# A change to a kernel

A Trainium2 kernel in raw Bass. Each change is traced through the code before it is run; then its result is given, and at the end why.

## The inputs

The reference program's inputs, by name, type and shape:

~~~text
x: float32 [4, 1024, 256]
ctx_1024: float32 [4, 77, 256]
L0_ffn_gate_w: float32 [16, 256]
L0_ffn_gate_b: float32 [16]
L0_ffn_We1: float32 [16, 256, 128]
L0_ffn_be1: float32 [16, 128]
L0_ffn_We2: float32 [16, 128, 256]
L0_ffn_be2: float32 [16, 256]
L0_ffn_We3: float32 [16, 256, 128]
L0_ffn_be3: float32 [16, 128]
L0_ffn_ws1: float32 [256, 256]
L0_ffn_bs1: float32 [256]
L0_ffn_ws2: float32 [256, 256]
L0_ffn_bs2: float32 [256]
L0_ffn_ws3: float32 [256, 256]
L0_ffn_bs3: float32 [256]
~~~

## The kernel

This version passes the check below. Parts that the changes do not touch are left out, as marked.

~~~python
import concourse.bass as bass
from concourse import mybir
ALU = mybir.AluOpType
ACT = mybir.ActivationFunctionType
AX = mybir.AxisListType
F32 = mybir.dt.float32
BF16 = mybir.dt.bfloat16
I32 = mybir.dt.int32
P = 128
QUAD = 32
B, S, D = 4, 1024, 256
CTX = 77
KC = D // P
CH = S // QUAD
W = CH + 1
CUT = 16
PARTS = ((0, CUT), (CUT, 40), (40, CTX))
NT = CTX + QUAD - 1
MASK_CUTS = (72, 36, 12, 0)
MASK_HALF = 36
TILES = B * S // P
TOK = B * S
E = 16
G = 4
I = 128
MS = 2
SLOT_TILES = (2 * TOK + E * (P - 1)) // P
SPARE_TILES = 16
RG = TOK + P
ROW = D + 2
WD = D + 2
XW = D + E
DUMP = 2 * TOK
BIG = 1e30
TINY = 1.2e-38
EPS = 1e-5
ROUND = 1.5 * 2.0 ** 23
GT = 8
EARLY = 6
CONSTS = 9
def build(nc, x, ctx, gate_w, gate_b, we1, be1, we2, be2, we3, be3, ws1, bs1, ws2, bs2, ws3, bs3, out):
    def sb(name, shape, dt=F32):
        return nc.alloc_sbuf_tensor(name, shape, dt)
    def ps(name, shape, dt=F32):
        return nc.alloc_psum_tensor(name, shape, dt)
    def sem(name):
        return nc.alloc_semaphore(name)
    cost_skew = nc.dram_tensor("cost_skew", (P, NT * W), F32, kind="Internal").ap()
    mask_skew = nc.dram_tensor("mask_skew", (P, NT * CH), BF16, kind="Internal").ap()
    slot_rows = nc.dram_tensor("slot_rows", (E * RG + SPARE_TILES * P, ROW), F32, kind="Internal").ap()
    results = nc.dram_tensor("results", (DUMP, D), F32, kind="Internal").ap()
    top = [(nc.sbuf_base + 63) // 64 * 64]
    def size(shape, dt):
        n = 2 if dt is BF16 else 4
        for k in shape[1:]:
            n *= k
        return (n + 31) // 32 * 32
    def place(name, shape, dt=F32, at=None):
        cursor = top if at is None else at
        off = cursor[0]
        cursor[0] = off + size(shape, dt)
        assert cursor[0] <= nc.sbuf_usable_end, (name, cursor[0])
        return nc.alloc_sbuf_tensor_at(name, shape, dt, offset=off)
    ident = place("ident", [P, P])
    identb = place("identb", [P, P], BF16)
    ones = place("ones", [P, QUAD])
    stats = place("stats", [P, CH, 6])
    sm = place("sm", [P, 10, CH])
# ... lines 69 to 77 left out
    w2 = place("w2", [P, E, WD])
    sw1 = place("sw1", [P, KC, MS * I])
    sw3 = place("sw3", [P, KC, MS * I])
    sw2 = place("sw2", [P, MS, D])
    sb1 = place("sb1", [P, MS])
    sb3 = place("sb3", [P, MS])
    gwT = place("gwT", [P, KC, E])
    gb = place("gb", [P, E])
    fill = place("fill", [P, ROW])
    before = place("before", [P, P], BF16)
    onesb = place("onesb", [P, P], BF16)
    base_e = place("base_e", [P, E], BF16)
    ids = place("ids", [P, TILES])
# ... lines 91 to 98 left out
    bs2_rows = place("bs2_rows", [P, D], BF16)
# ... lines 100 to 102 left out
    R = place("R", [P, NT + 1, W])
    m_at = top[0]
    M = place("M", [P, NT, W])
# ... lines 106 to 108 left out
    F = place("F", [P, NT, W])
    v_at = top[0]
    V = place("V", [P, NT + 1, W], BF16)
# ... lines 112 to 114 left out
    A = place("A", [P, NT + 1, W], BF16)
# ... lines 116 to 163 left out
    stage = place("stage", [P, TILES, ROW], at=cursor)
# ... lines 165 to 167 left out
    silu = place("silu", [P, 2, MS, 512], at=cursor)
# ... lines 169 to 176 left out
    psT = [[ps(f"psT{h}{c}", [P, 4, P]) for c in range(KC)] for h in range(2)]
# ... lines 178 to 192 left out
    psZ = [[psT[1][j][:, :, :].rearrange("p a b -> p (a b)") for j in range(2)], [psC[j][:, :] for j in range(2)]]
    def z_bank(g, j):
        return psZ[0 if g < 2 else 1][j]
    w13f = w13[:, :, :, :].rearrange("p c e i -> p (c e i)")
    w2f = w2[:, :, :].rearrange("p e d -> p (e d)")
    b2f = b2[:, :, :].rearrange("p e d -> p (e d)")
    def live(i, c):
        return not isinstance(i, int) or 0 <= 8 * i + c < SLOT_TILES
    def head(i, c):
        return isinstance(i, int) and 8 * i + c < 0
    def load_expert(eng, regs, i, c):
        eng.reg_load(regs[c % 4], etab[0:1, bass.ds(8 * i + c, 1)])
    def expert(eng, regs, c):
        return eng.snap(regs[c % 4], min_val=0, max_val=(E - 1) * WD)
    LOOPS = (SLOT_TILES - 16) // 8
    def pipeline(eng, step):
        for c in range(-1, 15):
            step(0, c)
        with eng.Fori(1, LOOPS + 1) as i:
            for c in range(7, 15):
                step(i, c)
        for c in range(8 * LOOPS + 15, SLOT_TILES + 3):
            step(0, c)
# ... lines 216 to 266 left out
    x2_turned = sem("x2_turned")
    x2T_ready = sem("x2T_ready")
    shifted = sem("shifted")
    expd = sem("expd")
# ... lines 271 to 294 left out
    h_ready = sem("h_ready")
    silu_ready = sem("silu_ready")
    act_ready = sem("act_ready")
    z_ready = sem("z_ready")
    z_used = sem("z_used")
    x_turned = sem("x_turned")
    xT_copied = sem("xT_copied")
    h_done = sem("h_done")
    w_act = sem("w_act")
    w_dve = sem("w_dve")
    silu_done = sem("silu_done")
    gated = sem("gated")
    y_done = sem("y_done")
    y_read = sem("y_read")
    id_copied = sem("id_copied")
    combined = sem("combined")
    etab_ready = sem("etab_ready")
    shared_small = sem("shared_small")
    tail_in = [sem(f"tail_in{i}") for i in range(4)]
    scattered = sem("scattered")
    split_step = sem("split_step")
    xs_loaded = [sem(f"xs_loaded{i}") for i in range(4)]
    res_out = [sem(f"res_out{i}") for i in range(8)]
    zeros_ready = sem("zeros_ready")
    bs2_loaded = sem("bs2_loaded")
    passed = sem("passed")
    xk_dram = x.rearrange("b (c k) d -> (b c) k d", k=CH)
    xn_dram = x.rearrange("b (t p) d -> p (b t) d", p=P)
    results_in = results.rearrange("(p t w) d -> p t w d", t=TILES, w=2)
    out_nat = out.rearrange("b (t p) d -> p (b t) d", p=P)
    with nc.Block() as block:
        @block.sync
        def _(sp):
# ... lines 328 to 332 left out
            for n in range(0, NT, 16):
                k = min(16, NT - n)
                sp.dma_start(cost_skew[:, n * W:(n + k) * W], zeros[:, 0:k * W]).then_inc(pads_zeroed, 16)
            sp.wait_ge(pads_zeroed, 16 * ((NT + 15) // 16))
            for part, (lo, hi) in enumerate(PARTS):
                sp.wait_ge(cost_ready[part], 1)
                for b in range(B):
                    dst = bass.AP(tensor=cost_skew.tensor, offset=(b * QUAD * NT + lo) * W,
                                  ap=[[(NT + 1) * W, QUAD], [1, (hi - lo) * W]])
                    sp.dma_start(dst, cost[QUAD * b:QUAD * b + QUAD, lo:hi, :].rearrange("p i w -> p (i w)")
                                 ).then_inc(cost_out, 16)
                sp.wait_ge(cost_out, 16 * B * (part + 1))
# ... lines 345 to 358 left out
            sp.dma_start(sw3[:, :, :], ws3.rearrange("(c p) i -> p c i", p=P)).then_inc(shared_small, 16)
            sp.dma_start(sw2[:, :, :], ws2.rearrange("(c p) d -> p c d", p=P)).then_inc(shared_small, 16)
            with nc.allow_non_contiguous_dma(reason="two columns of biases"):
                sp.dma_start(sb1[:, :], bs1.rearrange("(m p) -> p m", p=P)).then_inc(shared_small, 16)
                sp.dma_start(sb3[:, :], bs3.rearrange("(m p) -> p m", p=P)).then_inc(shared_small, 16)
            sp.dma_start(gb[:, :], gate_b.partition_broadcast(P)).then_inc(shared_small, 16)
            sp.dma_start(bs2b[:, :], bs2.partition_broadcast(P)).then_inc(bs2_loaded, 16)
# ... lines 366 to 372 left out
            def read_rows(lo, hi):
                for b in range(B):
                    src = bass.AP(tensor=mask_skew.tensor, offset=(b * QUAD * NT + lo) * CH,
                                  ap=[[(NT + 1) * CH, QUAD], [1, (hi - lo) * CH]])
                    sp.dma_start(maskU[QUAD * b:QUAD * b + QUAD, lo:hi, :].rearrange("p i w -> p (i w)"),
                                 src).then_inc(mask_in, 16)
            for part, lo in enumerate(MASK_CUTS):
# ... lines 380 to 393 left out
            sp.dma_start(b2[:, :, 0:D], be2.partition_broadcast(P)).then_inc(biases_loaded, 16)
            def load_slots(i, u):
                sp.reg_load(sp_row[u], rowtab[0:1, bass.ds(4 * i + u, 1)])
                at = sp.snap(sp_row[u], min_val=0, max_val=E * RG + (SPARE_TILES - 1) * P)
                sp.dma_start(xs[:, u, :], slot_rows[bass.ds(at, P), :]).then_inc(xs_loaded[u], 16)
            def load_later(i, u):
                sp.wait_ge(x_turned, 4 * i + u - 3)
                sp.wait_ge(id_copied, 4 * i + u - 3)
                load_slots(i, u)
            sp.wait_ge(etab_ready, 1)
            sp.wait_ge(spare_filled, 16 * SPARE_TILES)
            sp.wait_ge(filled, 16 * E)
            sp.wait_ge(scattered, 16 * 2 * TILES)
            for u in range(4):
                load_slots(0, u)
            with sp.Fori(1, SLOT_TILES // 4) as i:
                for u in range(4):
                    load_later(i, u)
            for u in range(SLOT_TILES % 4):
                load_later(SLOT_TILES // 4, u)
            for u in range(8):
                sp.wait_ge(res_out[u], 16 * len(range(u, SLOT_TILES, 8)))
            def load_results(g):
                sp.dma_start(back[:, g % 4, :, :, :], results_in[:, 4 * g:4 * g + 4, :, :]).then_inc(tail_in[g % 4], 16)
            for g in range(4):
# ... lines 419 to 426 left out
        def _(pool):
# ... lines 428 to 433 left out
            pool.affine_select(out=ident[:, :], in_=ident[:, :], compare_op=ALU.not_equal, fill=1.0, base=0,
                               pattern=[[-1, P]], channel_multiplier=1).then_inc(const_ready, 1)
            pool.memset(bs2_rows[:, :], 0.0).then_inc(bs2_zeroed, 1)
            pool.memset(onesb[:, :], 1.0).then_inc(pool_step, 1)
            pool.memset(before[:, :], 1.0).then_inc(pool_step, 1)
            pool.memset(low_e[:, :, :], TINY).then_inc(pool_step, 1)
# ... lines 440 to 444 left out
            pool.iota(rev_e[:, :], [[-1, E]], base=E, channel_multiplier=0,
                      allow_small_or_imprecise_dtypes=True).then_inc(const_ready, 1)
            pool.iota(first_row[:, :], [[RG, E]], base=0, channel_multiplier=0,
                      allow_small_or_imprecise_dtypes=True).then_inc(const_ready, 1)
            for n, (lo, each) in enumerate(((0, TOK // (P // 2)), (P // 2, P // (P // 2)))):
                pool.wait_ge(const_ready, 6 + n)
                pool.iota(base_e[lo:lo + P // 2, :], [[each, E]], base=0, channel_multiplier=0,
                          allow_small_or_imprecise_dtypes=True).then_inc(const_ready, 1)
            pool.wait_ge(const_ready, 8)
            pool.iota(ids[:, :], [[2, TILES]], base=0, channel_multiplier=2 * TILES,
                      allow_small_or_imprecise_dtypes=True).then_inc(const_ready, 1)
            pool.memset(fill[:, 0:D], 0.0).then_inc(fill_ready, 1)
            pool.iota(fill[:, D:ROW], [[1, 2]], base=DUMP, channel_multiplier=1,
                      allow_small_or_imprecise_dtypes=True).then_inc(fill_ready, 1)
            pool.wait_ge(ctx_loaded, 16)
            pool.tensor_copy(ctx_rest[:, :, :], ctx_sb[:, :, :])
# ... lines 461 to 481 left out
                if part == 0:
                    ins.then_inc(split_step, 1)
            ins.then_inc(parts_ready, 2)
            pool.wait_ge(mask_turned, 4)
            pool.iota(tile_no[:, :], [[1, SLOT_TILES]], base=0, channel_multiplier=0,
                      allow_small_or_imprecise_dtypes=True).then_inc(tables_ready, 1)
            pool.wait_ge(tables_ready, 1)
            pool.iota(tile_row[:, :], [[P, SLOT_TILES]], base=0, channel_multiplier=1,
                      allow_small_or_imprecise_dtypes=True).then_inc(tables_ready, 1)
            for T in range(TILES):
                pool.wait_ge(routed, T // GT + 1)
                pool.wait_ge(staged, T + 1)
                for w in range(2):
                    pool.indirect_dma_start(
                        out=slot_rows, out_offset=bass.IndirectOffsetOnAxis(ap=slot[:, w, T:T + 1], axis=0),
                        in_=stage[:, T, :], in_offset=None).then_inc(scattered, 16)
            def send(i, u):
                pool.wait_ge(y_read, 8 * i + u + 1)
                pool.sem_inc(passed, 1)
                pool.indirect_dma_start(
                    out=results, out_offset=bass.IndirectOffsetOnAxis(ap=idx[:, u:u + 1], axis=0),
                    in_=ys[:, u, :], in_offset=None, bounds_check=DUMP - 1,
                    oob_is_err=False).then_inc(res_out[u], 16)
            with pool.Fori(0, SLOT_TILES // 8) as i:
                for u in range(8):
                    send(i, u)
            for u in range(SLOT_TILES % 8):
                send(SLOT_TILES // 8, u)
        @block.scalar
        def _(act):
# ... lines 512 to 520 left out
            def copy_turned(n):
                act.wait_ge(turned, n + 1)
                if n >= 2:
                    act.wait_ge(dist_ready, n - 1)
                for c in range(KC):
                    ins = act.activation(xT[:, n % 2, c, :, :], psT[n % 2][c][:, :, :], ACT.Copy)
                ins.then_inc(xT_act, 1)
            def inverse_std(h):
                s = slice(CH // 2 * h, CH // 2 * (h + 1))
                act.wait_ge(var_ready, h + 1)
                act.activation(sm[:, 3, s], sm[:, 2, s], ACT.Ln).then_inc(log_ready, 1)
                act.wait_ge(log_ready, h + 1)
                act.activation(sm[:, 1, s], sm[:, 3, s], ACT.Exp, scale=-0.5).then_inc(std_ready, 1)
            def scaled(n):
                act.wait_ge(dist_ready, n + 1)
                act.wait_ge(norm_ready, n // 4 + 1)
                for k in range(4 * n, 4 * n + 4):
                    ins = act.activation(cost[:, :, 1 + k], psD[n % 2][:, k % 4, 0:CTX], ACT.Identity,
                                         scale=sm[:, 1, k:k + 1], bias=sm[:, 9, k:k + 1])
                ins.then_inc(dist_act, 1)
# ... lines 541 to 593 left out
            act.wait_ge(const_ready, CONSTS)
            act.activation(stage[:, :, D:D + 1], ids[:, :].unsqueeze(2), ACT.Copy).then_inc(ids_staged, 1)
            def turned2(n):
                act.wait_ge(x2_turned, n + 1)
                lo = n % 2 * 2 * P
                act.activation(x2T[:, n // 2, :, lo:lo + 2 * P],
                               psD[0][:, :, :].rearrange("p (c u) t -> p c (u t)", c=KC),
                               ACT.Copy).then_inc(x2T_ready, 1)
            def stage_tile(T):
                act.activation(stage[:, T, 0:D], xk[:, T, 0:D], ACT.Identity, scale=sm[:, 1, T:T + 1],
                               bias=sm[:, 4, T:T + 1]).then_inc(staged, 1)
            def exponentials(g):
                act.wait_ge(shifted, g + 1)
                act.activation(orig[:, GT * g:GT * g + GT, :], t1[:, :, :], ACT.Exp).then_inc(expd, 1)
            def shared_silu_half(g, m):
                act.wait_ge(h_ready, 2 * g + m + 1)
                if g >= 2:
                    act.wait_ge(z_ready, 2 * (g - 1))
                act.activation(silu[:, g % 2, m, :], psT[m][0][:, :, :].rearrange("p a b -> p (a b)"), ACT.Silu,
                               bias=sb1[:, m:m + 1]).then_inc(silu_ready, 1)
            act.wait_ge(shared_small, 96)
            for g in range(TILES // GT):
# ... lines 616 to 662 left out
        def _(pe):
# ... lines 664 to 686 left out
            def warm_up(n):
                for _ in range(n):
                    pe.matmul(psT[1][1][:, :, :].rearrange("p a b -> p (a b)"), onesb[:, :],
                              onesb[:, :].unsqueeze(1).to_broadcast([P, 4, P]), start=True, stop=True)
            def turn(n):
                h = n % 2
                pe.wait_ge(x_loaded[n // 2], 16)
                if n >= 2:
                    pe.wait_ge(xT_act, n - 1)
                for c in range(KC):
                    for k in range(4):
                        mm = pe.transpose(psT[h][c][:, k, :], xc[:, 4 * n + k, c * P:(c + 1) * P], ident[:, :])
                mm.then_inc(turned, 1)
# ... lines 700 to 730 left out
            def turn_nat(n):
                if n >= 2:
                    pe.wait_ge(nat_copied, n - 1)
                for c in range(KC):
                    for k in range(4):
                        mm = pe.transpose(psT[n % 2][c][:, k, :], xk[:, 4 * n + k, c * P:(c + 1) * P], ident[:, :])
                mm.then_inc(nat_turned, 1)
            def gate(n):
                pe.wait_ge(nat_copied, n + 1)
                for k in range(4):
                    for c in range(KC):
                        mm = pe.matmul(psL[:, 4 * n + k, :], xT[:, n % 2, c, k, :], gwT[:, c, :],
                                       start=(c == 0), stop=(c == KC - 1))
                mm.then_inc(x_gated, 1)
# ... lines 745 to 756 left out
            pe.wait_ge(bs2_step, 1)
            pe.matmul(psB, ident[:, :], bs2b[:, :], start=True, stop=False)
            pe.matmul(psB, minus[:, :], bs2_part[:, 0, :], start=False, stop=True).then_inc(bs2_left, 1)
            pe.wait_ge(bs2_step, 2)
            pe.matmul(psB, ident[:, :], bs2b[:, :], start=True, stop=False)
            pe.matmul(psB, minus[:, :], bs2_part[:, 0, :], start=False, stop=False)
            pe.matmul(psB, minus[:, :], bs2_part[:, 1, :], start=False, stop=True).then_inc(bs2_left, 1)
            pe.wait_ge(const_ready, CONSTS)
            pe.wait_ge(nat_copied, 8)
# ... lines 766 to 768 left out
            for q in range(4):
                dst = psT[q // 2][q % 2][0:CTX, :, :].rearrange("p a b -> p (a b)").bitcast(BF16)
                for k in range(8):
                    mm = pe.transpose(dst[:, k * P:(k + 1) * P], maskU[:, :, 8 * q + k], identb[:, :])
                mm.then_inc(mask_turned, 1)
            def gather(T):
                if T % GT == 0:
                    pe.wait_ge(maskT_ready, T // GT + 1)
                    pe.wait_ge(maskT_act, T // GT + 1)
                if T >= 2:
                    pe.wait_ge(x2_ready, T - 1)
                b, j = T // 8, T % 8
                lhs = maskT[:, 32 * b + 4 * j:32 * b + 4 * j + 4, :].rearrange("i p k -> i (p k)")
                for part in range(3):
                    mm = pe.matmul(psC[T % 2][:, 0:XW], lhs, ctx_parts[:, part, b, :], start=(part == 0), stop=(part == 2))
                mm.then_inc(gathered, 1)
            def turn2(n):
                pe.wait_ge(staged, 2 * n + 2)
                if n:
                    pe.wait_ge(x2T_ready, n)
                else:
                    pe.wait_ge(x_gate_ready, 1)
                for u in range(2):
                    for c in range(KC):
                        mm = pe.transpose(psD[0][:, 2 * c + u, :], stage[:, 2 * n + u, c * P:(c + 1) * P], ident[:, :])
                mm.then_inc(x2_turned, 1)
            def ranks(g):
                pe.wait_ge(oh_ready, g + 1)
                out_ = psR[:, GT * g:GT * g + GT, :]
                pe.matmul(out_, before[:, :], ohb[:, GT * g:GT * g + GT, :], start=True, stop=False)
                pe.matmul(out_, onesb[:, :], base_e[:, :].unsqueeze(1).to_broadcast([P, GT, E]), start=False, stop=False)
                if g:
                    pe.matmul(out_, onesb[:, :], prevb[:, g, :].unsqueeze(1).to_broadcast([P, GT, E]),
                              start=False, stop=False)
                for t in range(GT - 1):
                    later = GT - 1 - t
                    mm = pe.matmul(psR[:, GT * g + t + 1:GT * g + GT, :], onesb[:, :],
                                   ohb[:, GT * g + t, :].unsqueeze(1).to_broadcast([P, later, E]),
                                   start=False, stop=(t == GT - 2))
                mm.then_inc(ranked, 1)
            def shared_h(g, m):
                if g == 0:
                    pe.wait_ge(maskT_ready, B)
                    pe.wait_ge(maskT_act, B)
                elif m == 0 or g > 2:
                    pe.wait_ge(act_ready, 2 * g - 1 + m)
                else:
                    pe.wait_ge(z_used, 2 * g)
                for w, ps_ in ((sw1, psT[m][0]), (sw3, psT[m][1])):
                    for c in range(KC):
                        mm = pe.matmul(ps_[:, :, :].rearrange("p a b -> p (a b)"), w[:, c, m * P:(m + 1) * P],
                                       x2T[:, g, c, :], start=(c == 0), stop=(c == KC - 1))
                mm.then_inc(h_ready, 1)
            def shared_z(g):
                pe.wait_ge(act_ready, 2 * g + 2)
                for j in range(2):
                    if g == 2:
                        pe.wait_ge(x2_ready, TILES)
                        pe.wait_ge(fill_rows_ready, 2)
                    elif g > 2:
                        pe.wait_ge(z_used, 2 * (g - 1) + j + 1)
                    for u in range(2):
                        z = z_bank(g, j)[:, u * D:(u + 1) * D]
                        pe.matmul(z, onesb[0:3 * QUAD, :], bs2_rows[0:3 * QUAD, :], start=True, stop=False)
                        for m in range(MS):
                            mm = pe.matmul(z, silu[:, g % 2, m, (2 * j + u) * P:(2 * j + u + 1) * P], sw2[:, m, :],
                                           start=False, stop=(m == MS - 1))
                    mm.then_inc(z_ready, 1)
            pe.wait_ge(parts_ready, 3)
            pe.wait_ge(shared_small, 96)
            pe.wait_ge(bs2_split, 1)
            for T in range(GT + 5):
                gather(T)
            warm_up(6)
            for n in range(4):
                turn2(n)
            ranks(0)
            for T in range(GT + 5, 2 * GT):
                gather(T)
            for g in range(1, TILES // GT):
                n = GT * (g + 1)
                more = n < TILES
                if more:
                    gather(n)
                    gather(n + 1)
                if g >= 2:
                    shared_z(g - 2)
                pe.wait_ge(x2T_ready, 2 * g)
                shared_h(g - 1, 0)
                if more:
                    gather(n + 2)
                    gather(n + 3)
                turn2(4 * g)
                turn2(4 * g + 1)
                shared_h(g - 1, 1)
                turn2(4 * g + 2)
                turn2(4 * g + 3)
                ranks(g)
                if more:
                    for T in range(n + 4, n + GT):
                        gather(T)
            pe.wait_ge(totals_ready, 1)
            pe.wait_ge(x2_ready, TILES)
            pe.matmul(psN, onesb[:, :], prevb[:, TILES // GT, :], start=True, stop=True).then_inc(counted, 1)
            pe.wait_ge(x2T_ready, TILES // 2)
            for g in range(TILES // GT - 1, EARLY):
                shared_h(g, 0)
                shared_z(g - 1)
                shared_h(g, 1)
            shared_z(EARLY - 1)
            pe_expert = [pe.alloc_register(f"pe_expert{u}") for u in range(4)]
            def pe_step_of(i, c):
                q = 8 * i + c
                if live(i, c + 1):
                    r = c + 1
                    pe.wait_ge(xs_loaded[r % 4], 16 * (2 * i + r // 4 + 1))
                    if not head(i, r - 2):
# ... lines 886 to 902 left out
                if live(i, c - 1):
                    e = expert(pe, pe_expert, c - 1)
                    pe.wait_ge(gated, q)
                    if not head(i, c - 3):
                        pe.wait_ge(y_read, q - 2)
                    pe.matmul(psY[(c - 1) % 2], hgT[:, (c - 1) % 2, :], w2f[:, bass.ds(e, D)],
                              start=True, stop=True).then_inc(y_done, 1)
            pe.wait_ge(etab_ready, 1)
            pe.wait_ge(expert_weights_loaded, 112)
            pe.wait_ge(z_used, 2 * EARLY)
            pipeline(pe, pe_step_of)
            pe.wait_ge(y_read, SLOT_TILES)
            for g in range(EARLY, 8):
                for m in range(MS):
                    shared_h(g, m)
                shared_z(g)
        @block.vector
        def _(dve):
            done = [0]
            def link(ins):
                done[0] += 1
                ins.then_inc(dve_step, 1)
                dve.wait_ge(dve_step, done[0])
            def start(ins):
                done[0] += 1
                ins.then_inc(dve_step, 1)
            def settle():
                dve.wait_ge(dve_step, done[0])
            def variance(s, ready):
                me, m2e, mo, m2o = (stats[:, s, i] for i in (1, 2, 4, 5))
                dve.tensor_tensor(sm[:, 6, s], m2e, m2o, ALU.add)
                link(dve.tensor_tensor(sm[:, 5, s], me, mo, ALU.subtract))
                link(dve.tensor_tensor(sm[:, 5, s], sm[:, 5, s], sm[:, 5, s], ALU.mult))
                link(dve.scalar_tensor_tensor(out=sm[:, 6, s], in0=sm[:, 5, s], scalar=D / 4.0, in1=sm[:, 6, s],
                                              op0=ALU.mult, op1=ALU.add))
                dve.tensor_scalar(sm[:, 2, s], sm[:, 6, s], 1.0 / D, EPS, ALU.mult, ALU.add).then_inc(ready, 1)
            def minus_mean(s):
                link(dve.tensor_tensor(sm[:, 7, s], stats[:, s, 1], stats[:, s, 4], ALU.add))
                dve.tensor_scalar(sm[:, 0, s], sm[:, 7, s], -0.5, None, ALU.mult)
            def half(h):
                return slice(CH // 2 * h, CH // 2 * (h + 1))
            def statistics(g):
                dve.wait_ge(x_loaded[g], 16)
                for k in range(8 * g, 8 * g + 8):
                    ins = dve.bn_stats(stats[:, k, :], xc[:, k, :])
                start(ins)
            def inverse_root(s):
                v, r, t = sm[:, 2, s], sm[:, 1, s], sm[:, 8, s]
                link(dve.tensor_tensor(t, r, r, ALU.mult))
                link(dve.tensor_tensor(t, t, v, ALU.mult))
                link(dve.tensor_scalar(t, t, -0.5, 1.5, ALU.mult, ALU.add))
                link(dve.tensor_tensor(r, r, t, ALU.mult))
            def norms(h):
                s = half(h)
                r, t = sm[:, 1, s], sm[:, 8, s]
                dve.wait_ge(std_ready, h + 1)
                inverse_root(s)
                link(dve.tensor_tensor(t, r, r, ALU.mult))
                dve.tensor_tensor(sm[:, 9, s], sm[:, 6, s], t, ALU.mult).then_inc(norm_ready, 1)
            def squared(n):
                dve.wait_ge(dist_ready, n + 1)
                dve.wait_ge(norm_ready, n // 4 + 1)
                for k in range(4 * n, 4 * n + 4):
                    ins = dve.tensor_scalar(cost[:, :, 1 + k], psD[n % 2][:, k % 4, 0:CTX], sm[:, 1, k:k + 1],
                                            sm[:, 9, k:k + 1], ALU.mult, ALU.add)
                ins.then_inc(dist_dve, 1)
            dve.wait_ge(const_ready, 2)
            dve.tensor_copy(identb[:, :], ident[:, :]).then_inc(parts_ready, 1)
            dve.tensor_reduce(first_chunk[:, :], ident[:, 0:P:QUAD], AX.X, ALU.add)
            link(dve.tensor_reduce(last_chunk[:, :], ident[:, QUAD - 1:P:QUAD], AX.X, ALU.add))
            link(dve.memset(cost[:, :, 0:1], BIG))
            link(dve.tensor_scalar(cost[:, :, 0:1], cost[:, :, 0:1], first_chunk[:, :], None, ALU.mult))
            link(dve.memset(cost[:, 0, 0:1], 0.0))
            dve.memset(R[:, 0, :], BIG)
# ... lines 977 to 998 left out
            def clip(part):
                lo, hi = PARTS[part]
                c = cost[:, lo:hi, 1:W]
                ins = dve.tensor_tensor(c, c, aa_row[:, lo:hi].unsqueeze(2).to_broadcast([P, hi - lo, CH]), ALU.add)
                if part == 0:
                    link(ins)
                    ins = dve.tensor_scalar(c, c, 0.0, None, ALU.max)
                ins.then_inc(clipped, 1)
            def refine(part):
                lo, hi = PARTS[part]
                c, r, d, i = (m[:, lo:hi, 1:W] for m in (cost, root, rest, inv))
                if part == 0:
                    dve.wait_ge(clipped, 1)
                dve.wait_ge(inverted, part + 1)
                link(dve.tensor_tensor(r, c, i, ALU.mult))
                link(dve.scalar_tensor_tensor(out=d, in0=r, scalar=-0.5, in1=i, op0=ALU.mult, op1=ALU.mult))
                dve.scalar_tensor_tensor(out=c, in0=d, scalar=1.5, in1=r, op0=ALU.add,
                                         op1=ALU.mult).then_inc(cost_ready[part], 1)
# ... lines 1017 to 1029 left out
            def left_wins(t):
                dve.tensor_tensor(M[:, t, 1:W], R[:, t + 1, 0:CH], M[:, t, 1:W], ALU.is_lt)
            right = [QUAD - 1] + list(range(QUAD - 1))
            for t in range(NT):
                for part, (lo, _) in enumerate(PARTS):
                    if t == lo:
                        dve.wait_ge(cost_in[part], 16)
                start(dve.tensor_tensor(M[:, t, 1:W], R[:, t, 0:CH], R[:, t, 1:W], ALU.min))
                dve.tensor_tensor(F[:, t, 1:W], R[:, t, 0:CH], R[:, t, 1:W], ALU.is_le)
                settle()
                start(dve.tensor_tensor_scan(R[:, t + 1, :], M[:, t, :], cst[:, t, :], BIG,
                                             ALU.min, ALU.add))
                if t:
                    left_wins(t - 1)
# ... lines 1044 to 1049 left out
            link(dve.memset(cst[:, :, CH:W], 1.0))
            dve.tensor_scalar(cst[:, :, CH:W], cst[:, :, CH:W], last_chunk[:, :], None, ALU.mult)
            def flags(t):
                return dve.scalar_tensor_tensor(out=cst[:, t, 0:CH], in0=F[:, t, 1:W], scalar=0.5, in1=M[:, t, 1:W],
                                                op0=ALU.mult, op1=ALU.max)
            left = list(range(1, QUAD)) + [0]
            link(flags(NT - 1))
            def rev(tns, t):
                return bass.AP(tensor=tns, offset=t * W + CH, ap=[[tns.shape[1] * W, P], [-1, W]])
            def path(t):
                return dve.scalar_tensor_tensor(out=mask[:, t, :], in0=V[:, t, 1:W], scalar=1.0,
                                                in1=A[:, t + 1, 0:CH], op0=ALU.is_ge, op1=ALU.subtract)
# ... lines 1062 to 1077 left out
            for b in range(B):
                for q in (0, 2):
                    src = psT[q // 2][q % 2][0:CTX, :, :].rearrange("p a b -> p (a b)").bitcast(BF16)
                    src = src.rearrange("i (k p) -> i p k", k=8)
                    ins = dve.tensor_copy(maskT[:, QUAD * b:QUAD * b + QUAD, 8 * q:8 * q + 8],
                                          src[:, QUAD * b:QUAD * b + QUAD, :])
                ins.then_inc(maskT_ready, 1)
            def x2_stats(T):
                dve.wait_ge(x2_ready, T + 1)
                return dve.bn_stats(stats[:, T, :], xk[:, T, 0:D])
            def take(*Ts):
                for T in Ts:
                    if T >= TILES:
                        continue
                    dve.wait_ge(gathered, T + 1)
                    dve.tensor_tensor(xk[:, T, :], psC[T % 2][:, 0:XW], xk[:, T, :], ALU.add).then_inc(x2_ready, 1)
                    if T % GT:
                        x2_stats(T - 1)
            def shared_act(g):
                for m in range(MS):
                    dve.wait_ge(silu_ready, 2 * g + m + 1)
                    dve.scalar_tensor_tensor(out=silu[:, g % 2, m, :],
                                             in0=psT[m][1][:, :, :].rearrange("p a b -> p (a b)"),
                                             scalar=sb3[:, m:m + 1], in1=silu[:, g % 2, m, :],
                                             op0=ALU.add, op1=ALU.mult).then_inc(act_ready, 1)
            def shared_add(g):
                for j in range(2):
                    n = 2 * g + j
                    dve.wait_ge(z_ready, n + 1)
                    pair = xk[:, 2 * n:2 * n + 2, 0:D]
                    dve.tensor_tensor(pair, z_bank(g, j).rearrange("p (t d) -> p t d", t=2), pair,
                                      ALU.add).then_inc(z_used, 1)
            def over_e(ap):
                return ap.unsqueeze(2).to_broadcast([P, GT, E])
            def line(a):
                return a[:, :, :].rearrange("p t e -> p (t e)")
            def select(g):
                s = slice(GT * g, GT * g + GT)
                po = orig[:, s, :]
                HE = GT * E
# ... lines 1118 to 1124 left out
                dve.tensor_tensor(hi, pr[:, :, 0], pr[:, :, 1], ALU.max)
                link(dve.tensor_tensor(lo, pr[:, :, 0], pr[:, :, 1], ALU.min))
                hi2, lo2 = (a.rearrange("p (g two) -> p g two", two=2) for a in (hi, lo))
                gsf, gkf, gpf = (line(a) for a in (gs, gk, gp))
                dve.tensor_tensor(gsf, hi2[:, :, 0], hi2[:, :, 1], ALU.max)
                dve.tensor_tensor(gkf, hi2[:, :, 0], hi2[:, :, 1], ALU.min)
                link(dve.tensor_tensor(gpf, lo2[:, :, 0], lo2[:, :, 1], ALU.max))
                link(dve.tensor_tensor(gkf, gkf, gpf, ALU.max))
# ... lines 1133 to 1166 left out
            def weigh(g):
                s = slice(GT * g, GT * g + GT)
                link(dve.tensor_tensor(prod_w[:, :, :, :], orig[:, s, :].unsqueeze(1).to_broadcast([P, 2, GT, E]),
                                       oh[:, :, s, :], ALU.mult))
                return dve.tensor_reduce(wt[:, :, s], prod_w[:, :, :, :], AX.X, ALU.add)
            def place_rows(g):
                s = slice(GT * g, GT * g + GT)
                two = [P, 2, GT, E]
                dve.wait_ge(ranked, g + 1)
                link(dve.tensor_tensor(prod_s[:, :, :, :], psR[:, s, :].unsqueeze(1).to_broadcast(two), oh[:, :, s, :],
                                       ALU.mult))
                link(dve.tensor_reduce(slotf[:, :, :], prod_s[:, :, :, :], AX.X, ALU.add))
                if g == 0:
                    dve.wait_ge(ids_staged, 1)
                dve.tensor_copy(stage[:, s, D + 1:ROW], slotf[:, 0, :].unsqueeze(2))
                dve.tensor_copy(slot[:, :, s], slotf[:, :, :]).then_inc(routed, 1)
            dve.wait_ge(shared_small, 96)
            dve.wait_ge(const_ready, CONSTS)
            dve.wait_ge(x_nat, 64)
            dve.wait_ge(x_gate_ready, 1)
            take(*range(GT))
            for g in range(TILES // GT):
                s = slice(GT * g, GT * g + GT)
# ... lines 1190 to 1192 left out
                minus_mean(s)
                take(n, n + 1)
                dve.wait_ge(std2_ready, g + 1)
                inverse_root(s)
# ... lines 1197 to 1199 left out
                link(dve.tensor_reduce(r1[:, :], t1[:, :, :], AX.X, ALU.max))
                dve.tensor_tensor(t1[:, :, :], t1[:, :, :], over_e(r1[:, :]), ALU.subtract).then_inc(shifted, 1)
                take(n + 2)
                select(g)
                count(g)
                if g:
                    weigh(g - 1)
                if g == 0:
                    take(n + 3)
                if g >= 2:
                    shared_add(g - 2)
                place_rows(g)
                if g:
                    take(n + 3)
                    shared_act(g - 1)
                take(*range(n + 4, n + GT))
            dve.wait_ge(counted, 1)
            dve.tensor_tensor(fill_row[:, :], psN, first_row[:, :], ALU.add).then_inc(fill_rows_ready, 1)
            start(dve.tensor_scalar(te[:, :], psN, (P - 1) / 2.0, 1.0 / P, ALU.add, ALU.mult))
            settle()
            dve.memset(one_e[:, :], 1.0).then_inc(fill_rows_ready, 1)
            link(dve.tensor_scalar(te[:, :], te[:, :], ROUND, None, ALU.add))
            link(dve.tensor_scalar(te[:, :], te[:, :], -ROUND, None, ALU.add))
            dve.tensor_scalar(jump[:, :], te[:, :], -float(P), float(RG), ALU.mult, ALU.add)
            link(dve.tensor_tensor_scan(tend[:, :], one_e[:, :], te[:, :], 0.0, ALU.mult, ALU.add))
            link(weigh(TILES // GT - 1))
            shared_add(TILES // GT - 2)
            sq = [P, SLOT_TILES, E]
            dve.wait_ge(tables_ready, 2)
            link(dve.tensor_tensor(passed_e[:, :, :], tend[:, :].unsqueeze(1).to_broadcast(sq),
                                   tile_no[:, :].unsqueeze(2).to_broadcast(sq), ALU.is_le))
            start(dve.tensor_tensor(jumps[:, :, :], passed_e[:, :, :], jump[:, :].unsqueeze(1).to_broadcast(sq), ALU.mult))
            shared_act(TILES // GT - 1)
            link(dve.tensor_reduce(tmp[:, 0:SLOT_TILES], passed_e[:, :, :], AX.X, ALU.add))
            dve.tensor_scalar(etab[:, :], tmp[:, 0:SLOT_TILES], float(E - 1), float(WD), ALU.min, ALU.mult)
            link(dve.tensor_reduce(rowf[:, :], jumps[:, :, :], AX.X, ALU.add))
            link(dve.tensor_tensor(rowf[:, :], rowf[:, :], tile_row[:, :], ALU.add))
            dve.tensor_copy(rowtab[:, :], rowf[:, :]).then_inc(etab_ready, 1)
            shared_add(TILES // GT - 1)
            for g in range(TILES // GT, EARLY):
                shared_act(g)
                shared_add(g)
            dve_expert = [dve.alloc_register(f"dve_expert{u}") for u in range(4)]
            def dve_step_of(i, c):
                q = 8 * i + c
                if live(i, c - 2):
                    r = c - 2
                    e = expert(dve, dve_expert, r)
                    dve.wait_ge(y_done, q - 1)
                    if not head(i, r - 8):
                        dve.wait_ge(res_out[r % 8], 16 * (i + r // 8))
                    dve.tensor_tensor(ys[:, r % 8, :], psY[r % 2], b2f[:, bass.ds(e, D)],
                                      ALU.add).then_inc(y_read, 1)
                if live(i, c + 1):
                    load_expert(dve, dve_expert, i, c + 1)
                    e = expert(dve, dve_expert, c + 1)
                    if not head(i, c - 1):
                        dve.wait_ge(h_done, q)
                    dve.tensor_copy(w_now[:, (c + 1) % 2, 0, :], w13f[:, bass.ds(e, 2 * I)]).then_inc(w_dve, 1)
                if live(i, c):
                    e = expert(dve, dve_expert, c)
                    dve.wait_ge(xs_loaded[c % 4], 16 * (2 * i + c // 4 + 1))
                    if not head(i, c - 8):
                        dve.wait_ge(res_out[c % 8], 16 * (i + c // 8))
                    dve.scalar_tensor_tensor(out=idx[:, c % 8:c % 8 + 1], in0=xs[:, c % 4, D + 1:ROW],
                                             scalar=rowf[:, bass.ds(q, 1)], in1=xs[:, c % 4, D:D + 1],
                                             op0=ALU.not_equal, op1=ALU.add).then_inc(id_copied, 1)
                    dve.wait_ge(silu_done, q + 1)
                    if not head(i, c - 2):
                        dve.wait_ge(y_done, q - 1)
                    dve.scalar_tensor_tensor(out=hgT[:, c % 2, :], in0=psH[c % 2][:, P:2 * P],
                                             scalar=w13f[:, bass.ds(e + D + 1, 1)], in1=sg[:, c % 2, :],
                                             op0=ALU.add, op1=ALU.mult).then_inc(gated, 1)
            dve.wait_ge(biases_loaded, 16)
            dve.wait_ge(expert_weights_loaded, 112)
            pipeline(dve, dve_step_of)
            def combine(g):
                dve.wait_ge(tail_in[g % 4], 16 * (g // 4 + 1))
                for w in range(2):
                    for T in range(4 * g, 4 * g + 4):
                        ins = dve.scalar_tensor_tensor(out=xk[:, T, 0:D], in0=back[:, g % 4, T % 4, w, :],
                                                       scalar=wt[:, w, T:T + 1], in1=xk[:, T, 0:D],
                                                       op0=ALU.mult, op1=ALU.add)
                    if w == 0:
                        link(ins)
                ins.then_inc(combined, 1)
            for g in range(EARLY, 8):
                shared_act(g)
                combine(g - EARLY)
                shared_add(g)
            for g in range(8 - EARLY, 8):
                combine(g)
def kernel(**inputs):
    import numpy as _np
    import concourse.bacc as _bacc
    from concourse import mybir as _mybir
    from concourse.bass_utils import run_bass_kernel_spmd as _run
    nc = _bacc.Bacc("TRN2", target_bir_lowering=False, num_devices=1)
    arrays, args = {}, []
    names = ["x", "ctx_1024"] + ["L0_ffn_" + n for n in (
        "gate_w gate_b We1 be1 We2 be2 We3 be3 ws1 bs1 ws2 bs2 ws3 bs3").split()]
    for name in names:
        a = _np.ascontiguousarray(inputs[name])
        arrays[f"in_{name}"] = a
        args.append(nc.dram_tensor(f"in_{name}", a.shape, _mybir.dt.from_np(a.dtype), kind="ExternalInput").ap())
    out = nc.dram_tensor("out_0", (4, 1024, 256), _mybir.dt.float32, kind="ExternalOutput").ap()
    build(nc, *args, out)
    r = _run(nc, [arrays], core_ids=[0])
    return r.results[0]["out_0"]
~~~

## The check

Each version is built for the chip and then run in the instruction-level simulator with its race detector on. The run must end, and the outputs must be finite and agree with the reference within bounds. A version can fail by a data race, a semaphore race, a deadlock, NaN or inf, wrong values, a read of memory that it has not written, or a refusal by the build. The simulator fills memory that was never written with NaN and refuses most reads of bytes that still belong to an earlier tile. The race detector takes semaphore waits and drains, with what follows from them, as order. Queue order serves between TensorE's matmuls and transposes, except in the row-tile case below; on another engine it does not order a compute instruction's write after an earlier compute instruction's read, whatever the distance. It also counts as data races, when nothing orders them, two engines on one PSUM bank and 32-partition quadrant, reads included; two matmuls from different row tiles of one tiling mode into one bank and quadrant; and two Pool instructions in which different Q7 cores both read or both write the same 16 partitions, the cores being counted from each operand's start partition. A wait on an engine's compute instruction covers its earlier compute instructions. Most reads of SBUF or PSUM bytes last written under another tensor's name are refused, padding included.

## Change 1, to the kernel above

~~~diff
--- before.py
+++ after.py
@@ -36,7 +36,7 @@
 EPS = 1e-5
 ROUND = 1.5 * 2.0 ** 23
 GT = 8
-EARLY = 6
+EARLY = 5
 CONSTS = 9
 def build(nc, x, ctx, gate_w, gate_b, we1, be1, we2, be2, we3, be3, ws1, bs1, ws2, bs2, ws3, bs3, out):
     def sb(name, shape, dt=F32):
@@ -311,7 +311,7 @@
     etab_ready = sem("etab_ready")
     shared_small = sem("shared_small")
     tail_in = [sem(f"tail_in{i}") for i in range(4)]
-    scattered = sem("scattered")
+    scattered = [sem(f"scattered{w}") for w in range(2)]
     split_step = sem("split_step")
     xs_loaded = [sem(f"xs_loaded{i}") for i in range(4)]
     res_out = [sem(f"res_out{i}") for i in range(8)]
@@ -403,7 +403,8 @@
             sp.wait_ge(etab_ready, 1)
             sp.wait_ge(spare_filled, 16 * SPARE_TILES)
             sp.wait_ge(filled, 16 * E)
-            sp.wait_ge(scattered, 16 * 2 * TILES)
+            for w in range(2):
+                sp.wait_ge(scattered[w], 16 * TILES)
             for u in range(4):
                 load_slots(0, u)
             with sp.Fori(1, SLOT_TILES // 4) as i:
@@ -491,10 +492,13 @@
             for T in range(TILES):
                 pool.wait_ge(routed, T // GT + 1)
                 pool.wait_ge(staged, T + 1)
+                if T and T % 4 == 0:
+                    for w in range(2):
+                        pool.wait_ge(scattered[w], 16 * T)
                 for w in range(2):
                     pool.indirect_dma_start(
                         out=slot_rows, out_offset=bass.IndirectOffsetOnAxis(ap=slot[:, w, T:T + 1], axis=0),
-                        in_=stage[:, T, :], in_offset=None).then_inc(scattered, 16)
+                        in_=stage[:, T, :], in_offset=None).then_inc(scattered[w], 16)
             def send(i, u):
                 pool.wait_ge(y_read, 8 * i + u + 1)
                 pool.sem_inc(passed, 1)
@@ -814,26 +818,32 @@
                     pe.wait_ge(act_ready, 2 * g - 1 + m)
                 else:
                     pe.wait_ge(z_used, 2 * g)
+                pe.wait_ge(x2T_ready, min(2 * g + 2, TILES // 2))
                 for w, ps_ in ((sw1, psT[m][0]), (sw3, psT[m][1])):
                     for c in range(KC):
                         mm = pe.matmul(ps_[:, :, :].rearrange("p a b -> p (a b)"), w[:, c, m * P:(m + 1) * P],
                                        x2T[:, g, c, :], start=(c == 0), stop=(c == KC - 1))
                 mm.then_inc(h_ready, 1)
-            def shared_z(g):
-                pe.wait_ge(act_ready, 2 * g + 2)
-                for j in range(2):
+            def shared_z_tile(g, j, u):
+                if j == u == 0:
+                    pe.wait_ge(act_ready, 2 * g + 2)
+                if u == 0:
                     if g == 2:
                         pe.wait_ge(x2_ready, TILES)
                         pe.wait_ge(fill_rows_ready, 2)
                     elif g > 2:
                         pe.wait_ge(z_used, 2 * (g - 1) + j + 1)
+                z = z_bank(g, j)[:, u * D:(u + 1) * D]
+                pe.matmul(z, onesb[0:3 * QUAD, :], bs2_rows[0:3 * QUAD, :], start=True, stop=False)
+                for m in range(MS):
+                    mm = pe.matmul(z, silu[:, g % 2, m, (2 * j + u) * P:(2 * j + u + 1) * P], sw2[:, m, :],
+                                   start=False, stop=(m == MS - 1))
+                if u:
+                    mm.then_inc(z_ready, 1)
+            def shared_z(g):
+                for j in range(2):
                     for u in range(2):
-                        z = z_bank(g, j)[:, u * D:(u + 1) * D]
-                        pe.matmul(z, onesb[0:3 * QUAD, :], bs2_rows[0:3 * QUAD, :], start=True, stop=False)
-                        for m in range(MS):
-                            mm = pe.matmul(z, silu[:, g % 2, m, (2 * j + u) * P:(2 * j + u + 1) * P], sw2[:, m, :],
-                                           start=False, stop=(m == MS - 1))
-                    mm.then_inc(z_ready, 1)
+                        shared_z_tile(g, j, u)
             pe.wait_ge(parts_ready, 3)
             pe.wait_ge(shared_small, 96)
             pe.wait_ge(bs2_split, 1)
@@ -843,33 +853,30 @@
             for n in range(4):
                 turn2(n)
             ranks(0)
-            for T in range(GT + 5, 2 * GT):
+            for T in range(GT + 5, 2 * GT + 2):
                 gather(T)
             for g in range(1, TILES // GT):
                 n = GT * (g + 1)
                 more = n < TILES
                 if more:
-                    gather(n)
-                    gather(n + 1)
-                if g >= 2:
-                    shared_z(g - 2)
-                pe.wait_ge(x2T_ready, 2 * g)
-                shared_h(g - 1, 0)
-                if more:
                     gather(n + 2)
                     gather(n + 3)
-                turn2(4 * g)
-                turn2(4 * g + 1)
-                shared_h(g - 1, 1)
-                turn2(4 * g + 2)
-                turn2(4 * g + 3)
+                for pair in range(GT // 2):
+                    if g >= 2:
+                        shared_z_tile(g - 2, pair // 2, pair % 2)
+                    turn2(GT // 2 * g + pair)
+                    if pair == 1 and more:
+                        gather(n + 4)
+                shared_h(g - 1, 0)
                 ranks(g)
                 if more:
-                    for T in range(n + 4, n + GT):
+                    shared_h(g - 1, 1)
+                    for T in range(n + 5, min(n + GT + 2, TILES)):
                         gather(T)
             pe.wait_ge(totals_ready, 1)
             pe.wait_ge(x2_ready, TILES)
             pe.matmul(psN, onesb[:, :], prevb[:, TILES // GT, :], start=True, stop=True).then_inc(counted, 1)
+            shared_h(TILES // GT - 2, 1)
             pe.wait_ge(x2T_ready, TILES // 2)
             for g in range(TILES // GT - 1, EARLY):
                 shared_h(g, 0)
@@ -913,9 +920,11 @@
             pipeline(pe, pe_step_of)
             pe.wait_ge(y_read, SLOT_TILES)
             for g in range(EARLY, 8):
-                for m in range(MS):
-                    shared_h(g, m)
-                shared_z(g)
+                shared_h(g, 0)
+                if g > EARLY:
+                    shared_z(g - 1)
+                shared_h(g, 1)
+            shared_z(7)
         @block.vector
         def _(dve):
             done = [0]
@@ -1093,13 +1102,15 @@
                     dve.tensor_tensor(xk[:, T, :], psC[T % 2][:, 0:XW], xk[:, T, :], ALU.add).then_inc(x2_ready, 1)
                     if T % GT:
                         x2_stats(T - 1)
+            def shared_act_half(g, m):
+                dve.wait_ge(silu_ready, 2 * g + m + 1)
+                dve.scalar_tensor_tensor(out=silu[:, g % 2, m, :],
+                                         in0=psT[m][1][:, :, :].rearrange("p a b -> p (a b)"),
+                                         scalar=sb3[:, m:m + 1], in1=silu[:, g % 2, m, :],
+                                         op0=ALU.add, op1=ALU.mult).then_inc(act_ready, 1)
             def shared_act(g):
                 for m in range(MS):
-                    dve.wait_ge(silu_ready, 2 * g + m + 1)
-                    dve.scalar_tensor_tensor(out=silu[:, g % 2, m, :],
-                                             in0=psT[m][1][:, :, :].rearrange("p a b -> p (a b)"),
-                                             scalar=sb3[:, m:m + 1], in1=silu[:, g % 2, m, :],
-                                             op0=ALU.add, op1=ALU.mult).then_inc(act_ready, 1)
+                    shared_act_half(g, m)
             def shared_add(g):
                 for j in range(2):
                     n = 2 * g + j
@@ -1209,10 +1220,14 @@
                 if g >= 2:
                     shared_add(g - 2)
                 place_rows(g)
-                if g:
-                    take(n + 3)
-                    shared_act(g - 1)
-                take(*range(n + 4, n + GT))
+                if g == 0:
+                    take(*range(n + 4, n + GT))
+                elif n < TILES:
+                    take(n + 3, n + 4)
+                    shared_act_half(g - 1, 0)
+                    take(n + 5, n + 6)
+                    shared_act_half(g - 1, 1)
+                    take(n + 7)
             dve.wait_ge(counted, 1)
             dve.tensor_tensor(fill_row[:, :], psN, first_row[:, :], ALU.add).then_inc(fill_rows_ready, 1)
             start(dve.tensor_scalar(te[:, :], psN, (P - 1) / 2.0, 1.0 / P, ALU.add, ALU.mult))
@@ -1222,23 +1237,27 @@
             link(dve.tensor_scalar(te[:, :], te[:, :], -ROUND, None, ALU.add))
             dve.tensor_scalar(jump[:, :], te[:, :], -float(P), float(RG), ALU.mult, ALU.add)
             link(dve.tensor_tensor_scan(tend[:, :], one_e[:, :], te[:, :], 0.0, ALU.mult, ALU.add))
+            shared_act_half(TILES // GT - 2, 0)
             link(weigh(TILES // GT - 1))
-            shared_add(TILES // GT - 2)
             sq = [P, SLOT_TILES, E]
             dve.wait_ge(tables_ready, 2)
             link(dve.tensor_tensor(passed_e[:, :, :], tend[:, :].unsqueeze(1).to_broadcast(sq),
                                    tile_no[:, :].unsqueeze(2).to_broadcast(sq), ALU.is_le))
+            shared_act_half(TILES // GT - 2, 1)
             start(dve.tensor_tensor(jumps[:, :, :], passed_e[:, :, :], jump[:, :].unsqueeze(1).to_broadcast(sq), ALU.mult))
-            shared_act(TILES // GT - 1)
+            shared_act_half(TILES // GT - 1, 0)
             link(dve.tensor_reduce(tmp[:, 0:SLOT_TILES], passed_e[:, :, :], AX.X, ALU.add))
+            shared_add(TILES // GT - 2)
             dve.tensor_scalar(etab[:, :], tmp[:, 0:SLOT_TILES], float(E - 1), float(WD), ALU.min, ALU.mult)
+            shared_act_half(TILES // GT - 1, 1)
             link(dve.tensor_reduce(rowf[:, :], jumps[:, :, :], AX.X, ALU.add))
             link(dve.tensor_tensor(rowf[:, :], rowf[:, :], tile_row[:, :], ALU.add))
             dve.tensor_copy(rowtab[:, :], rowf[:, :]).then_inc(etab_ready, 1)
-            shared_add(TILES // GT - 1)
             for g in range(TILES // GT, EARLY):
-                shared_act(g)
-                shared_add(g)
+                shared_act_half(g, 0)
+                shared_add(g - 1)
+                shared_act_half(g, 1)
+            shared_add(EARLY - 1)
             dve_expert = [dve.alloc_register(f"dve_expert{u}") for u in range(4)]
             def dve_step_of(i, c):
                 q = 8 * i + c
@@ -1275,6 +1294,7 @@
             pipeline(dve, dve_step_of)
             def combine(g):
                 dve.wait_ge(tail_in[g % 4], 16 * (g // 4 + 1))
+                dve.wait_ge(z_used, 2 * g + 2)
                 for w in range(2):
                     for T in range(4 * g, 4 * g + 4):
                         ins = dve.scalar_tensor_tensor(out=xk[:, T, 0:D], in0=back[:, g % 4, T % 4, w, :],
@@ -1283,12 +1303,22 @@
                     if w == 0:
                         link(ins)
                 ins.then_inc(combined, 1)
-            for g in range(EARLY, 8):
-                shared_act(g)
-                combine(g - EARLY)
-                shared_add(g)
-            for g in range(8 - EARLY, 8):
-                combine(g)
+            shared_act(5)
+            combine(0)
+            combine(1)
+            shared_act_half(6, 0)
+            shared_add(5)
+            combine(2)
+            shared_act_half(6, 1)
+            combine(3)
+            shared_act_half(7, 0)
+            combine(4)
+            shared_add(6)
+            shared_act_half(7, 1)
+            combine(5)
+            combine(6)
+            shared_add(7)
+            combine(7)
 def kernel(**inputs):
     import numpy as _np
     import concourse.bacc as _bacc
~~~

### Trace

1. Hunks in order.
 - `EARLY` goes from 6 to 5: trip counts and `z_used` targets.
 - `scattered` becomes two semaphores.
 - SP waits on both of them.
 - Pool waits on both at T = 4, 8, ..., 28, and each scatter increments the one for its w.
 - `shared_h` gains a wait on `x2T_ready`; `shared_z` is split into `shared_z_tile(g, j, u)` (psT[1], psC, silu).
 - The PE group loop is reordered: gathers run two tiles further ahead, z tiles alternate with `turn2`, and h comes later; `shared_h(2, 1)` follows the psN matmul.
 - The PE tail interleaves h and z.
 - DVE gains `shared_act_half`; its group loop, post-loop and early loop are reordered.
 - `combine` gains a `z_used` wait, and the DVE tail is written out.

2. Scatter counts. At T=4 exactly four DMAs per w have been issued, so `scattered[w]` can reach at most 64, and the wait asks for `16 * T` = 64. At T=28 it asks for 448 of 448. The target always equals the whole count issued so far. Can a later DMA's partial increments satisfy it? No: none is in flight beyond the count. The Trainium skill warns that a shared DMA semaphore is unsafe below the full count; here the count is full. SP's two waits for 512 replace one wait for 1024, which covers the same 64 DMAs. Pool only waits for its own DMAs, so no cycle arises. The printed lines show no other use of the old name.

3. PE gathers. The prologue issues 0..12, then 13..17. g=1: 18, 19, 20, then 21..25. g=2: 26, 27, 28, then `range(29, min(34, 32))` = 29..31. g=3: none. Every T from 0 to 31 appears once and in order. DVE takes 0..7; in g=0 8, 9, 10, 11, then 12..15; in g=1 16, 17, 18, 19, 20, half, 21, 22, half, 23; g=2 the same up to 31; g=3 has n=32 and takes nothing. All 32 are taken in order.
 `gather(T)` waits `x2_ready, T - 1`. `gather(20)` needs take(18), which DVE does before `select(1)`. `gather(25)` needs take(23), which stands after act(0,1), and PE issued `shared_h(0, 1)` before `gather(21)`. `gather(28)` needs take(26), before `select(2)`. These PE–DVE waits close.

4. x2T. `x2T[:, n // 2, :, lo:lo + 2 * P]` shows that n = 2g and 2g+1 make up group g. `shared_h(g, ...)` now waits for 2g+2: 2 for g=0, 6 for g=2, 10 for g=4, 16 for g=7. That is exact, and it replaces the removed wait for 2*g, which was the same number for group g-1.

5. psT reuse. For g<2 z goes into psT[1][j]. z(0) waits `act_ready` 2, so ACT and DVE have finished with h(0,1). h(1,1) waits `z_used` 2 and h(2,1) waits `z_used` 4 before overwriting. h(1,0) needs `act_ready` 1, h(2,0) 3, h(3,0) 5, h(3,1) 6, h(4,0) 7, h(4,1) 8. Could DVE read a z bank while PE still fills it? `if u:` puts the increment on the second tile only; both tiles of j share the bank, and the next j has another bank. The order closes.

6. z(2) in psC waits `x2_ready` 32 and `fill_rows_ready` 2. The latter comes after `settle()`, hence after both DVE reads of psN. z(3) waits `z_used` 5 and 6, z(4) 7 and 8. The wait under `u == 0` precedes both tiles of a bank, so nothing was lost in the split.

7. The silu slots. ACT writes slot g%2 after `z_ready` 2(g-1), meaning z(g-2) is complete. silu(3) needs z(1): issued at PE g=3. silu(4) needs z(2): issued between h(3,0) and h(3,1). No early overwrite.

8. Group loop against DVE. g=2: PE issues z(0) and `turn2` 8..11, h(1,0), ranks(2), h(1,1). DVE does `select`, `shared_add(0)`, `place_rows(2)`, then act(1,0) and act(1,1). Is there a cycle? z(0) needs only act(0), done in g=1; ranks(2) needs `oh_ready`, from before `shared_add(0)`; h(1,1) needs `z_used` 2, from before `place_rows`. No cycle. g=3: z(1) needs act(1), done in g=2; then h(2,0), ranks(3), and `place_rows(3)` proceeds.

9. ACT in the group loop. ACT's body after `for g in range(TILES // GT):` is left out and the diff does not touch it. h(g-1,0) now follows all four `turn2` of g, and h(g-1,1) follows ranks(g). A silu half placed before the last `turned2` or before `exponentials(g)` would close a cycle; silu after them is sound. The printed lines do not decide this, so it stays as residual risk of a deadlock.

10. After the loop. PE: psN, h(2,1), h(3,0), z(2), h(3,1), h(4,0), z(3), h(4,1), z(4). DVE: act(2,0), act(2,1), act(3,0), add(2), act(3,1), act(4,0), add(3), act(4,1), add(4). h(3,0) needs act(2,0); z(2) needs act(2,1); h(4,0) needs act(3,0); z(3) needs act(3,1) and add(2); h(4,1) needs `act_ready` 8, met by act(3,1). Each precedes its user. The pipeline's `z_used` target is 10, and five adds give 10.

11. DVE hazards among the moved lines. `jumps` is issued with `start`; the following `link` on tmp waits for `done[0]`, which counts it too, before `rowf` reads `jumps`. tmp is linked before `etab`. The inserted act halves and adds touch silu, PSUM and xk, not these tables. Moving them removes no `link`.

12. The tail. PE: h(5,0), h(5,1), h(6,0), z(5), h(6,1), h(7,0), z(6), h(7,1), z(7). DVE: act(5), combine 0 and 1, act(6,0), add(5), combine 2, act(6,1), combine 3, act(7,0), combine 4, add(6), act(7,1), combine 5 and 6, add(7), combine 7. z(5) needs `act_ready` 12 and `z_used` 9 and 10: met. h(7,0) needs 13, met by act(6,0). z(6) needs 14 and `z_used` 11 and 12, met by act(6,1) and add(5). h(7,1) needs 14. z(7) needs 16 and `z_used` 13 and 14, met by act(7,1) and add(6). silu(7) needs `z_ready` 12, from z(5), which PE issues before h(7,0). No circle.

13. xk in `combine`. The Trainium skill says a same-engine read-after-write on the Vector engine needs a semaphore. add(g) writes tiles 4g..4g+3; combine(g) reads them after `z_used` 2g+2: combine(5) 12, combine(6) 14, combine(7) 16. All adds stand earlier on the same queue, so neither staleness nor a hang follows. Inside `combine` the `link` after w=0 orders the second addition. Combines still run 0..7, so `combined` counts mean the same groups.

14. `EARLY` = 5 leaves x2T group 5 to be read after the expert pipeline. The placement of x2T and back is left out. Groups 6 and 7 already lived that long, and no printed line writes over group 5.

15. Weighing. All visible counts, banks and hazards close. The riskiest new access is combine(6) and combine(7) on freshly added xk tiles, closed by `dve.wait_ge(z_used, 2 * g + 2)`. The remaining doubt is ACT's unseen order of silu halves, which would give a deadlock if it is wrong. The forecast is a pass.

Verdict before the run: it passes the check (chance of passing: 70 in 100).

### Result

The version passed the check. It also gave the right result on a Trainium2 chip.

## Why change 1 passed

A near version failed with a data race:

~~~text
RaceCondition: Single-core race (core 0)
READ(xk_58) without proper synchronization with prior op WRITE(xk_58) which is DVE instruction #1872, but this READ is only synchronized with DVE instructions through #1867.
Prior Instruction I-7324 : DVE TensorTensor wait:S[z_ready]>=15 out=[dt.float32@xk_58_set+7616:[[8704, 128], [272, 2], [1, 256]]] in=[dt.float32@psC0_set:[[512, 128], [1, 512]], dt.float32@xk_58_set+7616:[[8704, 128], [272, 2], [1, 256]]] op=AluOpType.add  update:S[z_used]++1
[cut]
~~~

From that version to this one:

~~~diff
--- before.py
+++ after.py
@@ -312,5 +312,5 @@
     shared_small = sem("shared_small")
     tail_in = [sem(f"tail_in{i}") for i in range(4)]
-    scattered = sem("scattered")
+    scattered = [sem(f"scattered{w}") for w in range(2)]
     split_step = sem("split_step")
     xs_loaded = [sem(f"xs_loaded{i}") for i in range(4)]
@@ -404,5 +404,6 @@
             sp.wait_ge(spare_filled, 16 * SPARE_TILES)
             sp.wait_ge(filled, 16 * E)
-            sp.wait_ge(scattered, 16 * 2 * TILES)
+            for w in range(2):
+                sp.wait_ge(scattered[w], 16 * TILES)
             for u in range(4):
                 load_slots(0, u)
@@ -493,9 +494,10 @@
                 pool.wait_ge(staged, T + 1)
                 if T and T % 4 == 0:
-                    pool.wait_ge(scattered, 16 * 2 * T)
+                    for w in range(2):
+                        pool.wait_ge(scattered[w], 16 * T)
                 for w in range(2):
                     pool.indirect_dma_start(
                         out=slot_rows, out_offset=bass.IndirectOffsetOnAxis(ap=slot[:, w, T:T + 1], axis=0),
-                        in_=stage[:, T, :], in_offset=None).then_inc(scattered, 16)
+                        in_=stage[:, T, :], in_offset=None).then_inc(scattered[w], 16)
             def send(i, u):
                 pool.wait_ge(y_read, 8 * i + u + 1)
@@ -1293,4 +1295,5 @@
             def combine(g):
                 dve.wait_ge(tail_in[g % 4], 16 * (g // 4 + 1))
+                dve.wait_ge(z_used, 2 * g + 2)
                 for w in range(2):
                     for T in range(4 * g, 4 * g + 4):
~~~

The weakest place is the rewritten DVE tail: `combine(7)` follows `shared_add(7)` with no `link` between them, and both use xk tiles 28 to 31. `dve.wait_ge(z_used, 2 * g + 2)` makes combine(7) wait for 16, the total after both adds of group 7.

The near version lacks that line. Its message names a write at +7616 = 28 × 272, so tile 28, waiting `z_ready` >= 15: the j=0 add of group 7. The read is likely combine(7)'s first one; the cut message does not print it. Sync reaching only #1867 fits the code: the four w=1 instructions of combine(6) are #1868 to #1871, just before #1872, which leaves #1867 as the `link` on its last w=0 instruction.

combine(6) is covered in either version, because combine(5)'s `link` comes after `shared_add(6)`. The kernel before the change was protected in the same way: its combine(2) to combine(6), each with a `link`, stood between `shared_add(7)` and combine(7).

The rule is from the message and a skill page: program order on VectorE does not make a read after a write safe; a semaphore wait does.

The split of `scattered` is not tied to this message; both forms wait for the full count issued.

The trace in hindsight. The forecast was right, and step 13 decided it: it found the add-to-combine dependence and the wait values 12, 14 and 16, which the recount confirms. One sentence of step 9 is too strong: `turn2(4 * g + 3)` needs only the `turned2` before the last one, and `shared_h(g - 1, 0)` stands before `ranks(g)`, so silu half 0 just before the last `turned2`, or after it but before `exponentials(g)`, closes no cycle by the printed waits; only half 1, whose matmuls follow `ranks(g)`, must come after `exponentials(g)`, if `oh_ready` depends on it. Step 15 names combine(6) beside combine(7); the near version's message points to group 7 only, since combine(5)'s `link` already covers add(6).

Steps 9 and 14 rested on left-out lines (ACT's loop, the placement of x2T), and step 8's source of `oh_ready` is not printed either. The pass settles step 9's deadlock doubt for the simulator, and the right result on a chip shows no hang in that run.

To carry over. When VectorE operations are reordered, check each read of a just-written tile for a semaphore wait between the two; a `link` in an operation that used to stand between them may have been the only cover.
